# A change to a kernel

A Trainium2 kernel in raw Bass. Each change is traced through the code before it is run; then its result is given, and at the end why.

## The inputs

From the reference program:

~~~python
kernel_name = 'mk_vit_tower_d1_tok_img1024_r4_8afc2c'
~~~

The reference program's inputs, by name, type and shape:

~~~text
x: float32 [64, 3, 96, 96]
L0_tok_ln1_w: float32 [768]
L0_tok_ln1_b: float32 [768]
L0_tok_lin_w: float32 [768, 256]
L0_tok_lin_b: float32 [256]
L0_tok_ln2_w: float32 [256]
L0_tok_ln2_b: float32 [256]
L0_tok_pos_embedding: float32 [1, 37, 256]
L0_tok_cls_token: float32 [1, 1, 256]
L0_attn_Wq: float32 [256, 256]
L0_attn_bq: float32 [256]
L0_attn_Wk: float32 [256, 256]
L0_attn_bk: float32 [256]
L0_attn_Wv: float32 [256, 256]
L0_attn_bv: float32 [256]
L0_attn_Wo: float32 [256, 256]
L0_attn_bo: float32 [256]
L0_ffn_Wg: float32 [256, 1024]
L0_ffn_bg: float32 [1024]
L0_ffn_Wu: float32 [256, 1024]
L0_ffn_bu: float32 [1024]
L0_ffn_Wd: float32 [1024, 256]
L0_ffn_bd: float32 [256]
L0_ffn_Wq: float32 [256, 512]
L0_ffn_keys: float32 [4, 64, 2, 64]
L0_ffn_down_embed: float32 [1024, 256]
L0_ffn_up_embed: float32 [1024, 256]
~~~

## The kernel

This version passes the check below. Parts that the changes do not touch are left out, as marked.

~~~python
from contextlib import ExitStack
import concourse.bass as bass
from concourse import mybir
F32 = mybir.dt.float32
F32R = mybir.dt.float32r
BF16 = mybir.dt.bfloat16
ALU = mybir.AluOpType
ACT = mybir.ActivationFunctionType
AX = mybir.AxisListType.X
B, CH, IMG, P = 64, 3, 96, 16
NP_ = (IMG // P) ** 2
S = NP_ + 1
PD = P * P * CH
D = 256
H, DK = 16, 16
G = 3
R = G * S
C = R + 1
NA = -(-B // G)
KP = PD // 128
KD = D // 128
HC = H // KD
HB = H // 4
N = B * S
NB = -(-N // 128)
F = 1024
KF = F // 128
PH, NK, RET = 4, 64, 64
NE = 1024
XR = NE // NK
T8 = 8
EPS = 1e-5
BIG = 65536.0
def late(t, n):
    return not isinstance(t, int) or t >= n
def steps(engine, body, n, ahead, behind):
    first = -ahead
    lo = 4
    hi = n - ahead
    hi -= (hi - lo) % 2
    for t in range(first, lo):
        body(t // 2, t % 2, lambda k, t=t: 0 <= t + k < n)
    with engine.Fori(lo // 2, hi // 2) as j:
        for u in (0, 1):
            body(j, u, lambda k: True)
    for t in range(hi, n + behind):
        body(t // 2, t % 2, lambda k, t=t: 0 <= t + k < n)
def tile_at(j, u, k):
    q = u + k
    return 2 * j + q, j + q // 2, q % 2
def vit_tower(nc, I, out, h1_dram):
    with ExitStack() as ctx:
        def sb(name, shape, dt=F32):
            return ctx.enter_context(nc.sbuf_tensor(name, shape, dt))
        def sem(name):
            return ctx.enter_context(nc.semaphore(name))
# ... lines 57 to 113 left out
        pos_zero = sem("pos_zero")
        phase_a_ready = sem("phase_a_ready")
        h1_stored = [sem("h1_stored0"), sem("h1_stored1")]
        h_loaded = [sem("h_loaded0"), sem("h_loaded1")]
        simw_ps = sem("simw_ps")
        simw_ready = sem("simw_ready")
        stf = sb("stf", [128, 2, 6])
        mvf = sb("mvf", [128, 2, 2])
        vef = sb("vef", [128, 1])
        rstdf = sb("rstdf", [128, 2])
        hf = sb("hf", [128, D])
        hfT = sb("hfT", [128, KD, 128])
        hfT_hi = sb("hfT_hi", [128, KD, 128], F32R)
        hfT_lo = sb("hfT_lo", [128, KD, 128], F32R)
        sims = sb("sims", [128, 2, 2, PH, NK])
        def ps(name, shape):
            return ctx.enter_context(nc.psum_tensor(name, shape, F32))
        ps_x = ps("ps_x", [128, 512])
        ps_yl = ps("ps_yl", [128, 2, 512])
        ps_y = ps_yl[:, 0, :]
        ps_l = ps_yl[:, 1, :]
        ps_o = ps("ps_o", [128, 512])
        ps_s = ps("ps_s", [128, 4, 512])
        ps_m, ps_e, ps_out = ps_x, ps_yl, ps_o
        ps_g = ps_s[:, 0:2, :]
        ps_u = ps_s[:, 2:4, :]
        names = ("stf_ready mvf_ready vef_ready rstdf_ready hf_ready hxb_ready hfT_ps hfT_ready hi_ready lo_ready "
                 "sim_ps sims_ready e_ps e_tanh gate_ps up_ps gate_ready gate_t_ready up_ready "
                 "silu_ready top_ready grid_ready best_ready rel_ready negm_ready erel_ready z_ready "
                 "rz_ready pair_ready exp_ready epair_ready picked_ready act_ready hid_ready "
                 "coef_ready half_ready sum_ready coefT_ps wT_ready out_ps res_ready "
                 "const_ready neg_mean_ready shift_ready stored0 stored1").split()
        q = {n: sem("b_" + n) for n in names}
        def by_feature(pe, ps, w, ms):
            for m in ms:
                for k in range(KD):
                    i = pe.matmul(ps[:, m // 4, (m % 4) * 128:(m % 4 + 1) * 128],
                                  w[:, k, m * 128:(m + 1) * 128], hfT[:, k, :], start=k == 0, stop=k == KD - 1)
            return i
        def sim_products(pe):
            for k in range(KD):
                pe.matmul(ps_m[:, :], hfT_hi[:, k, :], simw_lo[:, k, :], start=k == 0, stop=False)
                pe.matmul(ps_m[:, :], hfT_hi[:, k, :], simw_hi[:, k, :], start=False, stop=False)
                i = pe.matmul(ps_m[:, :], hfT_lo[:, k, :], simw_hi[:, k, :], start=False, stop=k == KD - 1)
            return i
        with ExitStack() as ca:
            def sa(name, shape, dt=F32):
                return ca.enter_context(nc.sbuf_tensor(name, shape, dt))
            lin_f = sa("lin_f", [128, KP, D])
            lin_hi = sa("lin_hi", [128, KP, D], F32R)
            lin_lo = sa("lin_lo", [128, KP, D], F32R)
            xin = sa("xin", [C, 2, PD])
            xn = sa("xn", [C, 2, PD])
            st1 = sa("st1", [C, 2, 12])
            st2 = sa("st2", [C, 2, 6])
            st3 = sa("st3", [C, 2, 6])
            mv1 = sa("mv1", [C, 2, 2])
            mv2 = sa("mv2", [C, 2, 2])
            mv3 = sa("mv3", [C, 2, 2])
            ve = sa("ve", [C, 3, 1])
            rstd = sa("rstd", [C, 3, 2])
# ... lines 175 to 200 left out
            x_loaded = [ctx.enter_context(nc.semaphore(f"x_loaded{u}")) for u in (0, 1)]
# ... lines 202 to 207 left out
            ve_ready = [ctx.enter_context(nc.semaphore(f"ve_ready{k}")) for k in range(3)]
# ... lines 209 to 275 left out
                def load_x(t, j, u):
                    if late(t, 2):
                        sp.wait_ge(xn_ready, t - 1)
                    sp.dma_start(xin[:, u, :], I["x"][t, :, :]).then_inc(x_loaded[u], 16)
                def store(t, j, u):
                    sp.wait_ge(h1_ready, t + 1)
                    if isinstance(t, int) and t == NA - 1:
                        new = B - (NA - 1) * G
                        sp.dma_start(h1_dram[(B - new) * S:B * S, :],
                                     h1[R - new * S:R, u, :]).then_inc(h1_stored[u], 16)
                    else:
                        sp.dma_start(h1_dram[bass.ds(t * R, R), :], h1[0:R, u, :]).then_inc(h1_stored[u], 16)
                def body(j, u, has):
                    if has(4) and late(tile_at(j, u, 4)[0], 4):
                        load_x(*tile_at(j, u, 4))
                    if has(-1):
                        store(*tile_at(j, u, -1))
                    if has(1) and not has(2):
                        for v in (0, 1):
                            sp.wait_ge(h1_stored[v], 16 * (2 - v))
                        for v in (0, 1):
                            sp.dma_start(hx[:, v, :], h1_dram[v * 128:(v + 1) * 128, :]).then_inc(h_loaded[v], 16)
# ... lines 298 to 332 left out
                def make_rstd(k, t, var, dst):
                    pool.tensor_tensor(ve[:, k, :], var, eps[0:C, :], ALU.add).then_inc(ve_ready[k], 1)
                    pool.wait_ge(ve_ready[k], t + 1)
                    return pool.tensor_tensor(dst, ve[:, k, :], mhalf[0:C, :], ALU.pow)
# ... lines 337 to 384 left out
            def _(dve):
                dve.memset(v_aug[:, :, :, :], 1.0).then_inc(heads_ready, 1)
                def fold_gain():
                    dve.wait_ge(w_lin, n_loads_lin)
                    dve.tensor_tensor(lin_f[:, :, :], lin_w[:, :, :],
                                      ln1_w[:, :].unsqueeze(2).to_broadcast([128, KP, D]),
                                      ALU.mult).then_inc(fold_ready, 1)
                    dve.wait_ge(lin_hi_ready, 1)
                    dve.tensor_tensor(lin_lo[:, :, :], lin_f[:, :, :], lin_hi[:, :, :],
                                      ALU.subtract).then_inc(lin_lo_ready, 1)
                def bf16_masks():
                    dve.wait_ge(w_a, n_loads_a)
                    dve.tensor_copy(mask_b[:, :], mask_f[:, :]).then_inc(mask_ready, 1)
                def fold_bias():
                    bf16_masks()
                    dve.wait_ge(bias_ps, 1)
                    dve.tensor_tensor(lin_bias[:, :], ps_o[0:C, 0:D], lin_bias[:, :], ALU.add).then_inc(bias_ready, 1)
                    dve.wait_ge(bias_ready, 1)
                def positions():
                    dve.wait_ge(w_b, n_loads_rows)
                    dve.tensor_tensor(pos_add[:, :], pos_add[:, :], pos[:, :], ALU.add).then_inc(pos_ready, 1)
                    dve.wait_ge(pos_ready, 1)
                def head_masks():
                    dve.wait_ge(w_a, n_loads_a)
                    dve.tensor_copy(headmask_b[:, :, :],
                                    headmask[:, :].unsqueeze(2).to_broadcast([128, HC, C])).then_inc(heads_ready, 1)
                    dve.wait_ge(heads_ready, 2)
                def aggregate(ready, mv, st, done, t, u):
                    if isinstance(t, int):
                        dve.wait_ge(ready, t + 1)
                    dve.bn_aggr(mv[:, u, :], st[:, u, :]).then_inc(done, 1)
                def normaliser(t, j, u):
                    if not isinstance(t, int):
                        dve.wait_ge(st2_ready, t + 3)
                    dve.wait_ge(pv_ps, t + 1)
                    pv = ps_o[0:C, 0:H * (DK + 1)].rearrange("p (h d) -> p h d", h=H)
                    dve.reciprocal(rden[:, :], pv[:, :, DK]).then_inc(rden_ready, 1)
                def normalise(t, j, u):
                    dve.wait_ge(rden_ready, t + 1)
                    pv = ps_o[0:C, 0:H * (DK + 1)].rearrange("p (h d) -> p h d", h=H)
                    dve.tensor_tensor(o[:, :].rearrange("p (h d) -> p h d", h=H), pv[:, :, 0:DK],
                                      rden[:, :].unsqueeze(2).to_broadcast([C, H, DK]),
                                      ALU.mult).then_inc(o_ready, 1)
                def row_max(t, j, u):
                    for b in range(4):
                        dve.wait_ge(s_ps, 4 * t + b + 1)
                        dve.tensor_reduce(mx[:, b * HB:(b + 1) * HB],
                                          ps_s[0:C, b, 0:HB * C].rearrange("p (h k) -> p h k", h=HB),
                                          AX, ALU.max).then_inc(max_ready, 1)
                def residual(t, j, u):
                    dve.wait_ge(wo_ps, t + 1)
                    dve.wait_ge(hb_ready, t + 1)
                    if late(t, 2):
                        dve.wait_ge(h1_stored[u], 16 * j)
                    dve.tensor_tensor(h1[:, u, :], ps_o[0:C, 0:D], hb[:, u, :], ALU.add).then_inc(h1_ready, 1)
                def stats1(t, j, u):
                    dve.wait_ge(x_loaded[u], 16 * (j + 1))
                    dve.bn_stats(st1[:, u, 0:6], xin[:, u, 0:PD // 2])
                    dve.bn_stats(st1[:, u, 6:12], xin[:, u, PD // 2:PD]).then_inc(st1_ready, 1)
                def norm1_first():
                    dve.wait_ge(rstd1_ready, 1)
                    dve.tensor_scalar(xn[:, 0, :], xin[:, 0, :], mv1[:, 0, 0:1], rstd[:, 0, 0:1],
                                      ALU.subtract, ALU.mult).then_inc(xn_ready, 1)
                    fold_gain()
                def embed(t, j, u):
                    if not late(t, 1):
                        fold_bias()
                    dve.wait_ge(lin_ps, t + 1)
                    dve.tensor_tensor(y[:, :], ps_l[0:C, 0:D], lin_bias[:, :], ALU.add).then_inc(y_ready, 1)
                    dve.wait_ge(y_ready, t + 1)
                    dve.bn_stats(st2[:, u, :], y[:, :]).then_inc(st2_ready, 1)
                def split_xT(t, j, u, part):
                    ks, ps = ((slice(0, 4), ps_x), (slice(4, KP), ps_y))[part]
                    n = ks.stop - ks.start
                    dve.wait_ge(xT_hi_ready, t + 1)
                    if late(t, 1):
                        dve.wait_ge(lin_ps, t)
                    if part == 1 and not isinstance(t, int):
                        dve.wait_ge(st3_ready, t)
                    dve.tensor_tensor(xT_lo[:, ks, :], ps[:, 0:n * C].rearrange("p (k c) -> p k c", k=n),
                                      xT_hi[:, ks, :], ALU.subtract).then_inc(xT_ready, 1)
                def layer_norm2(t, j, u):
                    dve.wait_ge(rstd2_ready, t + 1)
                    dve.tensor_scalar(yn[:, :], y[:, :], mv2[:, u, 0:1], rstd[:, 1, u:u + 1],
                                      ALU.subtract, ALU.mult).then_inc(yn_ready, 1)
                def weigh(t, j, u):
                    if not late(t, 1):
                        positions()
                    dve.wait_ge(yn_ready, t + 1)
                    dve.tensor_tensor(yw[:, :], yn[:, :], ln2_w[:, :], ALU.mult).then_inc(yw_ready, 1)
                def tokens(t, j, u):
                    dve.wait_ge(yw_ready, t + 1)
                    dve.tensor_tensor(h[:, u, :], yw[:, :], pos_add[:, :], ALU.add).then_inc(h_ready, 1)
                    dve.wait_ge(h_ready, t + 1)
                    dve.bn_stats(st3[:, u, :], h[:, u, :]).then_inc(st3_ready, 1)
                def norm3(t, j, u):
                    dve.wait_ge(rstd3_ready, t + 1)
                    dve.tensor_scalar(hn[:, :], h[:, u, :], mv3[:, u, 0:1], rstd[:, 2, u:u + 1],
                                      ALU.subtract, ALU.mult).then_inc(hn_ready, 1)
                def copy_hnT(t, j, u):
                    dve.wait_ge(hnT_ps, t + 1)
                    dve.tensor_copy(hnT[:, :, :],
                                    ps_y[:, 0:KD * C].rearrange("p (k c) -> p k c", k=KD)).then_inc(hnT_ready, 1)
                def values(t, j, u):
                    if not late(t, 1):
                        head_masks()
                    dve.wait_ge(v_ps, t + 1)
                    if not isinstance(t, int):
                        dve.wait_ge(st1_ready, t + 3)
                    dve.tensor_tensor(v_aug[:, u, :, 0:DK],
                                      ps_o[0:C, 0:D].rearrange("p (h d) -> p h d", h=H),
                                      bv[:, :].rearrange("p (h d) -> p h d", h=H), ALU.add).then_inc(v_ready, 1)
                def expand_k(t, j, u):
                    dve.wait_ge(kb_ready, t + 1)
                    for c in range(KD):
                        i = dve.tensor_tensor(k_exp[:, c, :, :], kTb[:, c, :].unsqueeze(1).to_broadcast([128, HC, C]),
                                              headmask_b[:, :, :], ALU.mult)
                    i.then_inc(kexp_ready, 1)
                def expand_q(t, j, u):
                    dve.wait_ge(qk_ready, t + 1)
                    for c in range(KD):
                        i = dve.tensor_tensor(q_exp[:, c, :, :], qT[:, c, :].unsqueeze(1).to_broadcast([128, HC, C]),
                                              headmask[:, :].unsqueeze(2).to_broadcast([128, HC, C]), ALU.mult)
                    i.then_inc(qexp_ready, 1)
                def first_of_phase_b():
                    dve.wait_ge(h_loaded[0], 16)
                    dve.bn_stats(stf[:, 0, :], hx[:, 0, :]).then_inc(q["stf_ready"], 1)
                    dve.wait_ge(q["stf_ready"], 1)
                    dve.bn_aggr(mvf[:, 0, :], stf[:, 0, :]).then_inc(q["mvf_ready"], 1)
                    dve.wait_ge(q["rstdf_ready"], 1)
                    dve.tensor_scalar(hf[:, :], hx[:, 0, :], mvf[:, 0, 0:1], rstdf[:, 0:1],
                                      ALU.subtract, ALU.mult).then_inc(q["hf_ready"], 1)
                    dve.wait_ge(simw_hi_ready, 1)
                    dve.tensor_tensor(simw_lo[:, :, :], simw[:, :, :], simw_hi[:, :, :],
                                      ALU.subtract).then_inc(simw_ready, 1)
                    dve.wait_ge(q["hi_ready"], 1)
                    dve.wait_ge(q["hfT_ready"], 1)
                    dve.tensor_tensor(hfT_lo[:, :, :], hfT[:, :, :], hfT_hi[:, :, :],
                                      ALU.subtract).then_inc(q["lo_ready"], 1)
                    dve.wait_ge(h_loaded[1], 16)
                    dve.bn_stats(stf[:, 1, :], hx[:, 1, :]).then_inc(q["stf_ready"], 1)
                    dve.wait_ge(q["stf_ready"], 2)
                    dve.bn_aggr(mvf[:, 1, :], stf[:, 1, :]).then_inc(q["mvf_ready"], 1)
                    dve.wait_ge(q["rstdf_ready"], 2)
                    dve.wait_ge(q["hfT_ps"], 1)
                    dve.tensor_scalar(hf[:, :], hx[:, 1, :], mvf[:, 1, 0:1], rstdf[:, 1:2],
                                      ALU.subtract, ALU.mult).then_inc(q["hf_ready"], 1)
                def body(j, u, has):
                    t1, u1 = tile_at(j, u, 1)[::2]
                    t3, u3 = tile_at(j, u, 3)[::2]
                    if has(1):
                        embed(*tile_at(j, u, 1))
                    if has(-1):
                        normaliser(*tile_at(j, u, -1))
                    if has(1):
                        aggregate(st2_ready, mv2, st2, mv2_ready, t1, u1)
                    if has(-1):
                        normalise(*tile_at(j, u, -1))
                    if has(0):
                        row_max(*tile_at(j, u, 0))
                    if has(1):
                        layer_norm2(*tile_at(j, u, 1))
                    if has(2):
                        split_xT(*tile_at(j, u, 2), 0)
                    if has(1):
                        weigh(*tile_at(j, u, 1))
                        tokens(*tile_at(j, u, 1))
                    if has(2):
                        split_xT(*tile_at(j, u, 2), 1)
                    if has(1):
                        aggregate(st3_ready, mv3, st3, mv3_ready, t1, u1)
                    if has(-1):
                        residual(*tile_at(j, u, -1))
                    if has(0) and not has(1):
# ... lines 559 to 576 left out
            def _(act):
                def copy_xT(t, j, u):
                    act.wait_ge(xT_ps, t + 1)
                    if late(t, 1):
                        act.wait_ge(lin_ps, t)
                    act.activation(xT_hi[:, 0:4, :], ps_x[:, 0:4 * C].rearrange("p (k c) -> p k c", k=4), ACT.Copy)
                    act.activation(xT_hi[:, 4:KP, :], ps_y[:, 0:2 * C].rearrange("p (k c) -> p k c", k=2),
                                   ACT.Copy).then_inc(xT_hi_ready, 1)
                    if late(t, 1) and not late(t, 2):
                        act.wait_ge(simw_ps, 1)
                        act.activation(simw[:, :, :], ps_s[:, 0:KD, :], ACT.Copy)
                        act.activation(simw_hi[:, :, :], ps_s[:, 0:KD, :], ACT.Copy).then_inc(simw_hi_ready, 1)
                def norm1(t, j, u):
                    act.wait_ge(shift1_ready, t + 1)
                    if late(t, 2):
                        act.wait_ge(xT_ps, t - 1)
                    act.activation(xn[:, u, :], xin[:, u, :], ACT.Identity, bias=shift1[:, u:u + 1],
                                   scale=rstd[:, 0, u:u + 1]).then_inc(xn_ready, 1)
                def copy_oT(t, j, u):
                    act.wait_ge(oT_ps, t + 1)
                    act.activation(oT[:, :, :], ps_o[:, 0:KD * C].rearrange("p (k c) -> p k c", k=KD),
                                   ACT.Copy).then_inc(oT_ready, 1)
                def exp_scores(t, j, u):
                    for b in range(4):
                        act.wait_ge(st_ps, 4 * t + b + 1)
                        i = act.activation(pT[:, b * HB:(b + 1) * HB, :],
                                           ps_s[0:C, b, 0:HB * C].rearrange("p (h q) -> p h q", h=HB),
                                           ACT.Exp, scale=float(DK) ** -0.5)
                    i.then_inc(p_ready, 1)
# ... lines 606 to 653 left out
                act.activation(sims[:, 0, :, :, :].rearrange("p a b c -> p (a b c)"), ps_m[:, :],
                               ACT.Copy).then_inc(q["sims_ready"], 1)
            @block.tensor
            def _(pe):
                def bias_product():
                    pe.wait_ge(rep_ready, 1)
                    for k in range(KP):
                        i = pe.matmul(ps_o[0:C, 0:D], ln1_b_rep[:, k, :], lin_w[:, k, :],
                                      start=k == 0, stop=k == KP - 1)
                    i.then_inc(bias_ps, 1)
# ... lines 664 to 677 left out
                def transpose_o(t, j, u):
                    pe.wait_ge(o_ready, t + 1)
                    for k in range(KD):
                        i = pe.transpose(ps_o[:, k * C:(k + 1) * C], o[:, k * 128:(k + 1) * 128], ident[0:C, 0:C])
                    i.then_inc(oT_ps, 1)
# ... lines 683 to 696 left out
                def project_o(t, j, u):
                    pe.wait_ge(oT_ready, t + 1)
                    for k in range(KD):
                        i = pe.matmul(ps_o[0:C, 0:D], oT[:, k, :], wo[:, k, :], start=k == 0, stop=k == KD - 1)
                    i.then_inc(wo_ps, 1)
                def scores(t, j, u):
                    pe.wait_ge(qexp_ready, t + 1)
                    for b in range(4):
                        c, s0 = b // 2, (b % 2) * HB
                        pe.wait_ge(max_ready, 4 * t + b + 1)
                        pe.matmul(ps_s[0:C, b, 0:HB * C], kT[:, c, :], q_exp[:, c, s0:s0 + HB, :],
                                  start=True, stop=False)
                def transpose_hn(t, j, u, has_next):
                    if has_next:
                        pe.wait_ge(xT_ready, 2 * t + 4)
                    pe.wait_ge(hn_ready, t + 1)
                    for k in range(KD):
                        i = pe.transpose(ps_y[:, k * C:(k + 1) * C], hn[:, k * 128:(k + 1) * 128], ident[0:C, 0:C])
                    i.then_inc(hnT_ps, 1)
                def shift(t, j, u):
                    for b in range(4):
                        if b % 2 == 0:
                            pe.wait_ge(diag_ready, 2 * t + b // 2 + 1)
                        pe.matmul(ps_s[0:C, b, 0:HB * C], sum_lhs[:, :], diag[:, b * HB:(b + 1) * HB, :],
                                  start=False, stop=True).then_inc(st_ps, 1)
                def project_v(t, j, u):
                    pe.wait_ge(hnT_ready, t + 1)
                    if not late(t, 1):
                        pe.wait_ge(w_a, n_loads_a)
                        pe.wait_ge(bias_ready, 1)
                    if late(t, 2):
                        pe.wait_ge(h1_ready, t - 1)
                    for k in range(KD):
                        i = pe.matmul(ps_o[0:C, 0:D], hnT[:, k, :], wv[:, k, :], start=k == 0, stop=k == KD - 1)
                    i.then_inc(v_ps, 1)
                def project(w, ps, m, done):
                    for k in range(KD):
                        i = pe.matmul(ps[:, m * C:(m + 1) * C], w[:, k, m * 128:(m + 1) * 128], hnT[:, k, :],
                                      start=k == 0, stop=k == KD - 1)
                    if m == KD - 1:
                        i.then_inc(done, 1)
                def fold_similarities():
                    pe.wait_ge(w_sim, 32)
                    for k in range(KD):
                        for n in range(2 * PH):
                            i = pe.matmul(ps_s[:, k, n * NK:(n + 1) * NK], wqf[:, n, k * 128:(k + 1) * 128],
                                          keys[:, n, :], start=True, stop=True)
                    i.then_inc(simw_ps, 1)
                def transpose_first():
                    pe.wait_ge(q["hf_ready"], 1)
                    for k in range(KD):
                        i = pe.transpose(ps_m[:, k * 128:(k + 1) * 128], hf[:, k * 128:(k + 1) * 128], ident[:, :])
                    i.then_inc(q["hfT_ps"], 1)
                def linear(t, k):
                    if k == 0:
                        pe.wait_ge(xT_ready, 2 * t + 2)
                        if late(t, 1):
                            pe.wait_ge(y_ready, t)
                        else:
                            pe.wait_ge(lin_lo_ready, 1)
                    pe.matmul(ps_l[0:C, 0:D], xT_hi[:, k, :], lin_lo[:, k, :], start=k == 0, stop=False)
                    pe.matmul(ps_l[0:C, 0:D], xT_hi[:, k, :], lin_hi[:, k, :], start=False, stop=False)
                    i = pe.matmul(ps_l[0:C, 0:D], xT_lo[:, k, :], lin_hi[:, k, :], start=False, stop=k == KP - 1)
                    if k == KP - 1:
                        i.then_inc(lin_ps, 1)
# ... lines 762 to 815 left out
                def body_after(j, u, has):
                    last = tile_at(j, u, -1)
                    pe.wait_ge(q["hi_ready"], 1)
                    pe.wait_ge(q["lo_ready"], 1)
                    pe.wait_ge(simw_ready, 1)
                    sim_products(pe).then_inc(q["sim_ps"], 1)
                    transpose_o(*last)
                    by_feature(pe, ps_g, wg, range(KF)).then_inc(q["gate_ps"], 1)
                    project_o(*last)
                    by_feature(pe, ps_u, wu, range(KF)).then_inc(q["up_ps"], 1)
                steps(pe, body, NA, 3, 0)
                body_after(NA // 2, NA % 2, None)
        with ExitStack() as cb:
            def sbb(name, shape, dt=F32):
                return cb.enter_context(nc.sbuf_tensor(name, shape, dt))
            hxb = sbb("hxb", [128, 2, D])
            gate = sbb("gate", [128, 2, KF, 128])
            gate_t = sbb("gate_t", [128, 2, KF, 128])
            upp = sbb("upp", [128, 2, KF, 128])
            act_a = sbb("act_a", [128, KF, 128])
            hid = sbb("hid", [128, KF, 128])
            de_t = sbb("de_t", [128, NE // 128, 128])
            silu2 = sbb("silu2", [128, NE // 128, 128])
            top = sbb("top", [128, 2, PH, T8])
            grid = sbb("grid", [128, PH, T8, T8])
            best = sbb("best", [128, PH, T8])
            rel = sbb("rel", [128, PH, T8])
            erel = sbb("erel", [128, PH, T8])
            neg_m = sbb("neg_m", [128, PH])
            zsum = sbb("zsum", [128, PH])
            rz = sbb("rz", [128, PH])
            pair = sbb("pair", [128, PH, XR, NK])
            epair = sbb("epair", [128, PH, XR, NK])
            picked = sbb("picked", [128, PH])
            picked_sum = sbb("picked_sum", [128, 1])
            heads_one = sbb("heads_one", [128, 1])
            neg_mean = sbb("neg_mean", [128, 1])
            shift = sbb("shift", [128, 1])
            coef = sbb("coef", [128, 2, NE])
            wT = sbb("wT", [128, NE // 128, 128])
            res = sbb("res", [128, 2, D])
            stored = [q["stored0"], q["stored1"]]
            block = cb.enter_context(nc.Block())
            def rows_at(t):
                return N - 128 if isinstance(t, int) and t == NB - 1 else t * 128
            @block.sync
            def _(sp):
                def load_h(t, j, u):
                    if late(t, 2):
                        sp.wait_ge(q["hf_ready"], t - 1)
                        sp.wait_ge(q["hxb_ready"], t - 1)
                    sp.dma_start(hx[:, u, :], h1_dram[bass.ds(rows_at(t), 128), :]).then_inc(h_loaded[u], 16)
                def store(t, j, u):
                    sp.wait_ge(q["res_ready"], t + 1)
                    new = N - (NB - 1) * 128 if isinstance(t, int) and t == NB - 1 else 128
                    sp.dma_start(out[bass.ds(rows_at(t) + 128 - new, new), :],
                                 res[128 - new:128, u, :]).then_inc(stored[u], 16)
                def body(j, u, has):
                    if has(3) and late(tile_at(j, u, 3)[0], 2):
                        load_h(*tile_at(j, u, 3))
                    if has(-1):
                        store(*tile_at(j, u, -1))
# ... lines 878 to 881 left out
            def _(pool):
                pool.memset(heads_one[:, :], float(PH)).then_inc(q["const_ready"], 1)
                def body(j, u, has):
                    if has(1):
                        t, _, tu = tile_at(j, u, 1)
                        pool.wait_ge(h_loaded[tu], 16 * (tile_at(j, u, 1)[1] + 1))
                        if late(t, 2):
                            pool.wait_ge(q["res_ready"], t - 1)
                        pool.tensor_tensor(hxb[:, tu, :], hx[:, tu, :], bd[:, :], ALU.add).then_inc(q["hxb_ready"], 1)
                    if has(2) and late(tile_at(j, u, 2)[0], 2):
                        t, _, tu = tile_at(j, u, 2)
                        pool.wait_ge(q["mvf_ready"], t + 1)
                        pool.tensor_tensor(neg_mean[:, :], mvf[:, tu, 0:1], minus_one[:, :],
                                           ALU.mult).then_inc(q["neg_mean_ready"], 1)
                        pool.tensor_tensor(vef[:, :], mvf[:, tu, 1:2], eps[:, :], ALU.add).then_inc(q["vef_ready"], 1)
                        pool.wait_ge(q["vef_ready"], t + 1)
                        pool.tensor_tensor(rstdf[:, tu:tu + 1], vef[:, :], mhalf[:, :],
# ... lines 899 to 902 left out
                        pool.tensor_tensor(shift[:, :], neg_mean[:, :], rstdf[:, tu:tu + 1],
                                           ALU.mult).then_inc(q["shift_ready"], 1)
                steps(pool, body, NB, 2, 1)
            @block.vector
            def _(dve):
                dve.wait_ge(q["const_ready"], 1)
                def stats(t, j, u):
                    dve.wait_ge(h_loaded[u], 16 * (j + 1))
                    dve.bn_stats(stf[:, u, :], hx[:, u, :]).then_inc(q["stf_ready"], 1)
                def aggregate(t, j, u):
                    if isinstance(t, int):
                        dve.wait_ge(q["stf_ready"], t + 1)
                    dve.bn_aggr(mvf[:, u, :], stf[:, u, :]).then_inc(q["mvf_ready"], 1)
                def split_hfT(t, j, u):
                    dve.wait_ge(q["hi_ready"], t + 1)
                    if late(t, 1):
                        dve.wait_ge(q["sim_ps"], t)
                    dve.tensor_tensor(hfT_lo[:, :, :], hfT[:, :, :], hfT_hi[:, :, :],
                                      ALU.subtract).then_inc(q["lo_ready"], 1)
                def expert_silu(t, j, u):
                    if late(t, 1):
                        dve.wait_ge(q["wT_ready"], t)
                    dve.wait_ge(q["e_tanh"], t + 1)
                    dve.scalar_tensor_tensor(silu2[:, :, :].rearrange("p a b -> p (a b)"),
                                             de_t[:, :, :].rearrange("p a b -> p (a b)"), 1.0,
                                             ps_e[:, :, :].rearrange("p a b -> p (a b)"),
                                             ALU.add, ALU.mult).then_inc(q["silu_ready"], 1)
                def top_keys(t, j, u):
                    if isinstance(t, int):
                        dve.wait_ge(q["sims_ready"], t + 1)
                    for p in range(2):
                        for n in range(PH):
                            i = dve.max(top[:, p, n, :], sims[:, u, p, n, :])
                    i.then_inc(q["top_ready"], 1)
                def top_pairs(t, j, u):
                    dve.wait_ge(q["top_ready"], t + 1)
                    dve.tensor_tensor(grid[:, :, :, :],
                                      top[:, 0, :, :].unsqueeze(3).to_broadcast([128, PH, T8, T8]),
                                      top[:, 1, :, :].unsqueeze(2).to_broadcast([128, PH, T8, T8]),
                                      ALU.add).then_inc(q["grid_ready"], 1)
                def best_pairs(t, j, u):
                    for n in range(PH):
                        i = dve.max(best[:, n, :], grid[:, n, :, :].rearrange("p a b -> p (a b)"))
                    i.then_inc(q["best_ready"], 1)
                def relative(t, j, u):
                    dve.wait_ge(q["best_ready"], t + 1)
                    dve.tensor_scalar(neg_m[:, :], best[:, :, 0], -1.0, None, ALU.mult).then_inc(q["negm_ready"], 1)
                    dve.tensor_tensor(rel[:, :, :], best[:, :, :],
                                      best[:, :, 0:1].to_broadcast([128, PH, T8]),
                                      ALU.subtract).then_inc(q["rel_ready"], 1)
                def normaliser(t, j, u):
                    dve.wait_ge(q["erel_ready"], t + 1)
                    dve.tensor_reduce(zsum[:, :], erel[:, :, :], AX, ALU.add).then_inc(q["z_ready"], 1)
                    dve.wait_ge(q["z_ready"], t + 1)
                    dve.reciprocal(rz[:, :], zsum[:, :]).then_inc(q["rz_ready"], 1)
                def pair_sums(t, j, u, n):
                    if n == 0:
                        dve.wait_ge(q["grid_ready"], t + 1)
                    dve.tensor_tensor(pair[:, n, :, :],
                                      sims[:, u, 0, n, 0:XR].unsqueeze(2).to_broadcast([128, XR, NK]),
                                      sims[:, u, 1, n, :].unsqueeze(1).to_broadcast([128, XR, NK]),
                                      ALU.add).then_inc(q["pair_ready"], 1)
                def pick(t, j, u, n):
                    dve.wait_ge(q["epair_ready"], PH * t + n + 1)
                    dve.scalar_tensor_tensor(pair[:, n, :, :].rearrange("p a b -> p (a b)"),
                                             pair[:, n, :, :].rearrange("p a b -> p (a b)"), best[:, n, T8 - 1:T8],
                                             epair[:, n, :, :].rearrange("p a b -> p (a b)"),
                                             ALU.is_ge, ALU.mult, accum_out=picked[:, n:n + 1]).then_inc(q["picked_ready"], 1)
                def add_heads(t, j, u, n):
                    dve.wait_ge(q["picked_ready"], PH * t + n + 2)
                    if n and not isinstance(t, int):
                        dve.wait_ge(q["sims_ready"], t + 2)
                    a, b, done = (n, n + 1, q["half_ready"] if n else q["coef_ready"])
                    dve.tensor_tensor(coef[:, n // 2, :], pair[:, a, :, :].rearrange("p a b -> p (a b)"),
                                      pair[:, b, :, :].rearrange("p a b -> p (a b)"), ALU.add).then_inc(done, 1)
                def rest_of(t, j, u):
                    dve.wait_ge(q["picked_ready"], PH * t + PH)
                    dve.tensor_reduce(picked_sum[:, :], picked[:, :], AX, ALU.add).then_inc(q["sum_ready"], 1)
                def add_rest(t, j, u):
                    dve.wait_ge(q["half_ready"], t + 1)
                    dve.wait_ge(q["sum_ready"], t + 1)
                    dve.scalar_tensor_tensor(coef[:, 1, NE - 1:NE], coef[:, 1, NE - 1:NE], picked_sum[:, 0:1],
                                             heads_one[:, :], ALU.subtract, ALU.add).then_inc(q["coef_ready"], 1)
                def weights(t, j, u):
                    dve.wait_ge(q["coefT_ps"], t + 1)
                    dve.wait_ge(q["silu_ready"], t + 1)
                    if late(t, 1):
                        dve.wait_ge(q["out_ps"], t)
                    dve.scalar_tensor_tensor(wT[:, :, :].rearrange("p a b -> p (a b)"),
                                             silu2[:, :, :].rearrange("p a b -> p (a b)"), 0.5,
                                             ps_g[:, :, :].rearrange("p a b -> p (a b)"),
                                             ALU.mult, ALU.mult).then_inc(q["wT_ready"], 1)
                def mlp_a(t, j, u):
                    if not isinstance(t, int):
                        dve.wait_ge(q["stf_ready"], t + 3)
                    dve.wait_ge(q["gate_t_ready"], t + 1)
                    dve.scalar_tensor_tensor(act_a[:, :, :], gate_t[:, u, :, :], 1.0, gate[:, u, :, :],
                                             ALU.add, ALU.mult).then_inc(q["act_ready"], 1)
                def mlp_b(t, j, u):
                    dve.wait_ge(q["act_ready"], t + 1)
                    dve.wait_ge(q["up_ready"], t + 1)
                    if late(t, 1):
                        dve.wait_ge(q["out_ps"], t)
                    dve.scalar_tensor_tensor(hid[:, :, :], act_a[:, :, :], 0.5, upp[:, u, :, :],
                                             ALU.mult, ALU.mult).then_inc(q["hid_ready"], 1)
                def result(t, j, u):
                    dve.wait_ge(q["hxb_ready"], t + 1)
                    dve.wait_ge(q["out_ps"], t + 1)
                    if late(t, 2):
                        dve.wait_ge(stored[u], 16 * j)
                    dve.tensor_tensor(res[:, u, :], ps_out[:, 0:D], hxb[:, u, :], ALU.add).then_inc(q["res_ready"], 1)
                def body(j, u, has):
                    now, nxt, prv = tile_at(j, u, 0), tile_at(j, u, 1), tile_at(j, u, -1)
                    second = tile_at(j, u, 2)
                    norm_second = has(2) and late(second[0], 2)
                    if has(0):
                        top_keys(*now)
                    if has(-1):
                        weights(*prv)
                    if has(0):
                        top_pairs(*now)
                        pair_sums(*now, 0)
                        best_pairs(*now)
                        relative(*now)
                        pair_sums(*now, 1)
                    if has(1) and late(nxt[0], 1):
                        split_hfT(*nxt)
                    if has(0):
                        normaliser(*now)
                        expert_silu(*now)
                        pair_sums(*now, 2)
                        pair_sums(*now, 3)
                    if has(-1):
                        result(*prv)
                    if norm_second:
                        stats(*second)
                    if has(0):
                        mlp_a(*now)
                    if norm_second:
                        aggregate(*second)
                    if has(0):
                        pick(*now, 0)
                        mlp_b(*now)
                        pick(*now, 1)
                        pick(*now, 2)
                        add_heads(*now, 0)
# ... lines 1049 to 1054 left out
            def _(act):
                def copy_hfT(t, j, u):
                    act.wait_ge(q["hfT_ps"], t + 1)
                    act.activation(hfT[:, :, :], ps_m[:, 0:D].rearrange("p (k c) -> p k c", k=KD),
                                   ACT.Copy).then_inc(q["hfT_ready"], 1)
                    act.activation(hfT_hi[:, :, :], ps_m[:, 0:D].rearrange("p (k c) -> p k c", k=KD),
                                   ACT.Copy).then_inc(q["hi_ready"], 1)
                def norm(t, j, u):
                    act.wait_ge(q["shift_ready"], t - 1)
                    act.wait_ge(q["hfT_ps"], t)
                    act.activation(hf[:, :], hx[:, u, :], ACT.Identity, bias=shift[:, 0:1],
                                   scale=rstdf[:, u:u + 1]).then_inc(q["hf_ready"], 1)
                def copy_sims(t, j, u):
                    act.wait_ge(q["sim_ps"], t + 1)
                    act.activation(sims[:, u, :, :, :].rearrange("p a b c -> p (a b c)"), ps_m[:, :],
                                   ACT.Copy).then_inc(q["sims_ready"], 1)
                def gates(t, j, u):
                    act.wait_ge(q["gate_ps"], t + 1)
                    for m in range(KF):
                        i = act.activation(gate[:, u, m, :], ps_g[:, m // 4, (m % 4) * 128:(m % 4 + 1) * 128],
                                           ACT.Identity, bias=bg[:, m:m + 1])
                    i.then_inc(q["gate_ready"], 1)
                    act.wait_ge(q["gate_ready"], t + 1)
                    act.activation(gate_t[:, u, :, :], gate[:, u, :, :], ACT.Tanh, scale=0.5).then_inc(q["gate_t_ready"], 1)
                def ups(t, j, u):
                    act.wait_ge(q["up_ps"], t + 1)
                    for m in range(KF):
                        i = act.activation(upp[:, u, m, :], ps_u[:, m // 4, (m % 4) * 128:(m % 4 + 1) * 128],
                                           ACT.Identity, bias=bu[:, m:m + 1])
                    i.then_inc(q["up_ready"], 1)
                def expert_tanh(t, j, u):
                    act.wait_ge(q["e_ps"], t + 1)
                    if late(t, 1):
                        act.wait_ge(q["silu_ready"], t)
                    act.activation(de_t[:, :, :].rearrange("p a b -> p (a b)"),
                                   ps_e[:, :, :].rearrange("p a b -> p (a b)"), ACT.Tanh, scale=0.5).then_inc(q["e_tanh"], 1)
                def exp_best(t, j, u):
                    act.wait_ge(q["rel_ready"], t + 1)
                    act.activation(erel[:, :, :], rel[:, :, :], ACT.Exp).then_inc(q["erel_ready"], 1)
                def shares(t, j, u, n):
                    act.wait_ge(q["negm_ready"], t + 1)
                    act.wait_ge(q["pair_ready"], PH * t + n + 1)
                    act.activation(epair[:, n, :, :], pair[:, n, :, :], ACT.Exp,
                                   bias=neg_m[:, n:n + 1]).then_inc(q["exp_ready"], 1)
                    act.wait_ge(q["exp_ready"], PH * t + n + 1)
                    act.wait_ge(q["rz_ready"], t + 1)
                    act.activation(epair[:, n, :, :], epair[:, n, :, :], ACT.Copy,
                                   scale=rz[:, n:n + 1]).then_inc(q["epair_ready"], 1)
# ... lines 1103 to 1131 left out
            def _(pe):
                def transpose_h(t, j, u):
                    pe.wait_ge(q["hf_ready"], t + 1)
                    if late(t, 1):
                        pe.wait_ge(q["sims_ready"], t)
                    for k in range(KD):
                        i = pe.transpose(ps_m[:, k * 128:(k + 1) * 128], hf[:, k * 128:(k + 1) * 128], ident[:, :])
                    i.then_inc(q["hfT_ps"], 1)
                def similarities(t, j, u):
                    pe.wait_ge(q["hfT_ready"], t + 1)
                    pe.wait_ge(q["lo_ready"], t + 1)
                    sim_products(pe).then_inc(q["sim_ps"], 1)
                def experts(t, j, u):
                    pe.wait_ge(q["silu_ready"], t)
                    by_feature(pe, ps_e, down, range(KF)).then_inc(q["e_ps"], 1)
                def gate_up(t, j, u):
                    if late(t, 2):
                        pe.wait_ge(q["wT_ready"], t - 1)
                    else:
                        pe.wait_ge(q["gate_ready"], t)
                    by_feature(pe, ps_g, wg, range(KF)).then_inc(q["gate_ps"], 1)
                    pe.wait_ge(q["up_ready"], t)
                    by_feature(pe, ps_u, wu, range(KF)).then_inc(q["up_ps"], 1)
                def mlp_out(t, j, u):
                    pe.wait_ge(q["hid_ready"], t + 1)
                    if late(t, 1):
                        pe.wait_ge(q["res_ready"], t)
                    for m in range(KF):
                        pe.matmul(ps_out[:, 0:D], hid[:, m, :], wd[:, m, :], start=m == 0, stop=False)
                def transpose_coef(t, j, u, has_next):
                    if has_next:
                        pe.wait_ge(q["gate_ready"], t + 2)
                    for half in range(2):
                        pe.wait_ge(q["coef_ready"], 2 * t + half + 1)
                        for m in range(NE // 128):
                            i = pe.matmul(ps_g[:, m // 4, (m % 4) * 128:(m % 4 + 1) * 128],
                                          coef[:, half, m * 128:(m + 1) * 128], ident[:, :],
                                          start=half == 0 and m % 4 == 0, stop=half == 1 and m % 4 == 3,
                                          is_transpose=True)
                    i.then_inc(q["coefT_ps"], 1)
                def experts_out(t, j, u):
                    pe.wait_ge(q["wT_ready"], t + 1)
                    for m in range(NE // 128):
                        i = pe.matmul(ps_out[:, 0:D], wT[:, m, :], up[:, m, :], start=False, stop=m == NE // 128 - 1)
                    i.then_inc(q["out_ps"], 1)
# ... lines 1177 to 1194 left out
_WEIGHTS = None
def kernel(**inputs):
# ... lines 1197 to 1200 left out
    def rows(w):
        return np.ascontiguousarray(w.reshape(-1, 128, w.shape[1]).transpose(1, 0, 2))
    def cols(b):
        return np.ascontiguousarray(b.reshape(-1, 128).T)
# ... lines 1205 to 1217 left out
    mask = np.concatenate([
        np.concatenate([ones, image_q]), np.concatenate([ones, image]),
        np.tile(np.concatenate([far, near_k]), (1, HB)), np.tile(np.concatenate([far, near_q]), (1, HB)),
# ... lines 1221 to 1243 left out
    args = {k[3:]: nc.dram_tensor(k, v.shape, F32, kind="ExternalInput").ap() for k, v in feeds.items()}
    out = nc.dram_tensor("out", (N, D), F32, kind="ExternalOutput").ap()
    h1_dram = nc.dram_tensor("h1_dram", (N, D), F32, kind="Internal").ap()
# ... lines 1247 to 1250 left out
~~~

## The check

Each version is built for the chip and then run in the instruction-level simulator with its race detector on. The run must end, and the outputs must be finite and agree with the reference within bounds. A version can fail by a data race, a semaphore race, a deadlock, NaN or inf, wrong values, a read of memory that it has not written, or a refusal by the build. The simulator fills memory that was never written with NaN and refuses most reads of bytes that still belong to an earlier tile.

## Change 1, to the kernel above

~~~diff
--- before.py
+++ after.py
@@ -126,6 +126,11 @@
         hfT_hi = sb("hfT_hi", [128, KD, 128], F32R)
         hfT_lo = sb("hfT_lo", [128, KD, 128], F32R)
         sims = sb("sims", [128, 2, 2, PH, NK])
+        top = sb("top", [128, 2, PH, T8])
+        grid = sb("grid", [128, PH, T8, T8])
+        best = sb("best", [128, PH, T8])
+        rel = sb("rel", [128, PH, T8])
+        neg_m = sb("neg_m", [128, PH])
         def ps(name, shape):
             return ctx.enter_context(nc.psum_tensor(name, shape, F32))
         ps_x = ps("ps_x", [128, 512])
@@ -156,6 +161,29 @@
                 pe.matmul(ps_m[:, :], hfT_hi[:, k, :], simw_hi[:, k, :], start=False, stop=False)
                 i = pe.matmul(ps_m[:, :], hfT_lo[:, k, :], simw_hi[:, k, :], start=False, stop=k == KD - 1)
             return i
+        def top_keys(dve, t, j, u):
+            if isinstance(t, int):
+                dve.wait_ge(q["sims_ready"], t + 1)
+            for p in range(2):
+                for n in range(PH):
+                    i = dve.max(top[:, p, n, :], sims[:, u, p, n, :])
+            i.then_inc(q["top_ready"], 1)
+        def top_pairs(dve, t, j, u):
+            dve.wait_ge(q["top_ready"], t + 1)
+            dve.tensor_tensor(grid[:, :, :, :],
+                              top[:, 0, :, :].unsqueeze(3).to_broadcast([128, PH, T8, T8]),
+                              top[:, 1, :, :].unsqueeze(2).to_broadcast([128, PH, T8, T8]),
+                              ALU.add).then_inc(q["grid_ready"], 1)
+        def best_pairs(dve, t, j, u):
+            for n in range(PH):
+                i = dve.max(best[:, n, :], grid[:, n, :, :].rearrange("p a b -> p (a b)"))
+            i.then_inc(q["best_ready"], 1)
+        def relative(dve, t, j, u):
+            dve.wait_ge(q["best_ready"], t + 1)
+            dve.tensor_scalar(neg_m[:, :], best[:, :, 0], -1.0, None, ALU.mult).then_inc(q["negm_ready"], 1)
+            dve.tensor_tensor(rel[:, :, :], best[:, :, :],
+                              best[:, :, 0:1].to_broadcast([128, PH, T8]),
+                              ALU.subtract).then_inc(q["rel_ready"], 1)
         with ExitStack() as ca:
             def sa(name, shape, dt=F32):
                 return ca.enter_context(nc.sbuf_tensor(name, shape, dt))
@@ -506,6 +534,12 @@
                         i = dve.tensor_tensor(q_exp[:, c, :, :], qT[:, c, :].unsqueeze(1).to_broadcast([128, HC, C]),
                                               headmask[:, :].unsqueeze(2).to_broadcast([128, HC, C]), ALU.mult)
                     i.then_inc(qexp_ready, 1)
+                def best_of_phase_b():
+                    top_keys(dve, 0, 0, 0)
+                    top_pairs(dve, 0, 0, 0)
+                    dve.wait_ge(q["grid_ready"], 1)
+                    best_pairs(dve, 0, 0, 0)
+                    relative(dve, 0, 0, 0)
                 def first_of_phase_b():
                     dve.wait_ge(h_loaded[0], 16)
                     dve.bn_stats(stf[:, 0, :], hx[:, 0, :]).then_inc(q["stf_ready"], 1)
@@ -540,6 +574,8 @@
                         aggregate(st2_ready, mv2, st2, mv2_ready, t1, u1)
                     if has(-1):
                         normalise(*tile_at(j, u, -1))
+                    if has(-1) and not has(0):
+                        best_of_phase_b()
                     if has(0):
                         row_max(*tile_at(j, u, 0))
                     if has(1):
@@ -836,12 +872,7 @@
             hid = sbb("hid", [128, KF, 128])
             de_t = sbb("de_t", [128, NE // 128, 128])
             silu2 = sbb("silu2", [128, NE // 128, 128])
-            top = sbb("top", [128, 2, PH, T8])
-            grid = sbb("grid", [128, PH, T8, T8])
-            best = sbb("best", [128, PH, T8])
-            rel = sbb("rel", [128, PH, T8])
             erel = sbb("erel", [128, PH, T8])
-            neg_m = sbb("neg_m", [128, PH])
             zsum = sbb("zsum", [128, PH])
             rz = sbb("rz", [128, PH])
             pair = sbb("pair", [128, PH, XR, NK])
@@ -927,29 +958,6 @@
                                              de_t[:, :, :].rearrange("p a b -> p (a b)"), 1.0,
                                              ps_e[:, :, :].rearrange("p a b -> p (a b)"),
                                              ALU.add, ALU.mult).then_inc(q["silu_ready"], 1)
-                def top_keys(t, j, u):
-                    if isinstance(t, int):
-                        dve.wait_ge(q["sims_ready"], t + 1)
-                    for p in range(2):
-                        for n in range(PH):
-                            i = dve.max(top[:, p, n, :], sims[:, u, p, n, :])
-                    i.then_inc(q["top_ready"], 1)
-                def top_pairs(t, j, u):
-                    dve.wait_ge(q["top_ready"], t + 1)
-                    dve.tensor_tensor(grid[:, :, :, :],
-                                      top[:, 0, :, :].unsqueeze(3).to_broadcast([128, PH, T8, T8]),
-                                      top[:, 1, :, :].unsqueeze(2).to_broadcast([128, PH, T8, T8]),
-                                      ALU.add).then_inc(q["grid_ready"], 1)
-                def best_pairs(t, j, u):
-                    for n in range(PH):
-                        i = dve.max(best[:, n, :], grid[:, n, :, :].rearrange("p a b -> p (a b)"))
-                    i.then_inc(q["best_ready"], 1)
-                def relative(t, j, u):
-                    dve.wait_ge(q["best_ready"], t + 1)
-                    dve.tensor_scalar(neg_m[:, :], best[:, :, 0], -1.0, None, ALU.mult).then_inc(q["negm_ready"], 1)
-                    dve.tensor_tensor(rel[:, :, :], best[:, :, :],
-                                      best[:, :, 0:1].to_broadcast([128, PH, T8]),
-                                      ALU.subtract).then_inc(q["rel_ready"], 1)
                 def normaliser(t, j, u):
                     dve.wait_ge(q["erel_ready"], t + 1)
                     dve.tensor_reduce(zsum[:, :], erel[:, :, :], AX, ALU.add).then_inc(q["z_ready"], 1)
@@ -1015,21 +1023,30 @@
                     now, nxt, prv = tile_at(j, u, 0), tile_at(j, u, 1), tile_at(j, u, -1)
                     second = tile_at(j, u, 2)
                     norm_second = has(2) and late(second[0], 2)
-                    if has(0):
-                        top_keys(*now)
+                    best_due = has(0) and late(now[0], 1)
+                    if best_due:
+                        top_keys(dve, *now)
                     if has(-1):
                         weights(*prv)
-                    if has(0):
-                        top_pairs(*now)
+                    if best_due:
+                        top_pairs(dve, *now)
+                    if has(0):
                         pair_sums(*now, 0)
-                        best_pairs(*now)
-                        relative(*now)
+                    if has(0) and not best_due:
+                        split_hfT(*nxt)
+                        expert_silu(*now)
+                    if best_due:
+                        best_pairs(dve, *now)
+                        relative(dve, *now)
+                    if has(0):
                         pair_sums(*now, 1)
-                    if has(1) and late(nxt[0], 1):
+                    if has(1) and late(nxt[0], 2):
                         split_hfT(*nxt)
                     if has(0):
                         normaliser(*now)
+                    if best_due:
                         expert_silu(*now)
+                    if has(0):
                         pair_sums(*now, 2)
                         pair_sums(*now, 3)
                     if has(-1):
~~~

### Trace

1. Hunks in order.
 - `top`, `grid`, `best`, `rel`, `neg_m` become outer-scope tensors, allocated with `sb` before both phases.
 - `top_keys`, `top_pairs`, `best_pairs`, `relative` move out with `dve` as a parameter. They use `sims_ready`, `top_ready`, `grid_ready`, `best_ready`, `negm_ready` and `rel_ready`.
 - New `best_of_phase_b()` in phase A's vector stream runs the four for tile 0.
 - It is called under `has(-1) and not has(0)`, after `normalise`.
 - The five `sbb` tensors and the four old functions go from phase B.
 - In phase B's vector body, tile 0 skips those four, and `split_hfT(1)` and `expert_silu(0)` run right after `pair_sums(0,0)`. Later tiles are guarded by `best_due`.

2. How often does the new call run? NA = ceil(64/3) = 22, and the stream has `has(-1)` work, so the epilogue reaches t=22. For t=-3..3, `has(-1)` true implies `has(0)` true. In the Fori both lambdas return True, so `not has(0)` is False. At t=22, `has(-1)` tests 21 < 22 and `has(0)` tests 22 < 22. It runs exactly once.

3. Can the vector engine hang there on `dve.wait_ge(q["sims_ready"], 1)`? The increment is the scalar engine's final `act.activation(sims[:, 0, ...])`, fed by `sim_products(pe).then_inc(q["sim_ps"], 1)` in `body_after`. That needs `hi_ready`, `lo_ready` and `simw_ready`. The last two come from `first_of_phase_b`; its call site is unseen, the likely place being the `has(0) and not has(1)` branch, at t=21, one body earlier. The scalar engine must also finish `copy_oT(21)` first, if that sits in its steps. It waits for `oT_ps`, from `transpose_o(last)`, which waits for `o_ready` 22. `normalise(21)` gives that, and it stands before the new call. Had the call preceded `normalise`, this would be a cycle; it does not.

4. What now waits behind the call? `residual(21)`, which increments `h1_ready`. Its printed waiters are SP's `store` (t+1) and `project_v` with `h1_ready, t - 1`; the latter has no tile at 22 or beyond. SP's load of the first two `hx` tiles waits for early stores only (`16 * (2 - v)`). No printed instruction leading to `sims_ready` needs `h1_ready` 22. The scalar body is partly left out, so a wait there cannot be excluded, but none is shown.

5. Data order inside the new sequence. A read on the vector engine of what that engine has just written needs a wait or an explicit drain here, since the Trainium skill's Vector page says the automatic DRAIN after each op does not make a read-after-write safe.
 - `top_pairs` waits for `top_ready` 1, which is attached to the eighth `max`. In-order Vector execution puts the seven others before it.
 - `best_pairs` would read `grid` unsynchronised, because in phase B the wait sits in `pair_sums`. Here the added `dve.wait_ge(q["grid_ready"], 1)` supplies it.
 - `relative` waits for `best_ready` 1.

 Each dependency has its wait.

6. Who writes the moved buffers before phase B reads them? `exp_best(0)` waits for `rel_ready` 1 and reads the outer `rel`. `shares(0,n)` waits for `negm_ready` 1 and reads `neg_m`. `pick(0,n)` reads `best[:, n, 7]`, and the vector stream waited for `best_ready` 1 in phase A. All names resolve to the single outer tensors, since the `sbb` versions are gone. The tensors share no lifetime with phase A's inner allocations.

7. Semaphore counts. Phase A gives each of the six one increment (`sims_ready` already had it). Phase B's tile 1 therefore takes `top_ready` to 2 and waits for t+1 = 2. The last tile, t=18 (NB = ceil(2368/128) = 19), takes it to 19. In the Fori, `late(now[0], 1)` is True for a non-int, so every tile there runs all four. Tiles 1 to 3 and those after the Fori do so as ints. None is skipped or doubled.

8. Phase B vector body by hand.
 - At t=-1: `has(0)` is false and `late(0, 2)` is false, so no split.
 - At t=0: `best_due` is False. `pair_sums(0,0)` finds `grid_ready` 1 already met, and `sims[:, 0]` was ordered by the phase A wait. Then come `split_hfT(1)`, `expert_silu(0)`, `pair_sums(0,1)`, `normaliser(0)`, `pair_sums(0,2)` and `pair_sums(0,3)`.
 - At t=1: `split_hfT(2)` stands in its old place.
 - At t=18: `has(1)` is false.

 Tile 1's split occurs once, so `lo_ready` keeps its count.

9. Does the earlier `split_hfT(1)` race? It waits for `hi_ready` 2 and `sim_ps` 1. The first covers both scalar copies, as `hfT` is written before `hfT_hi` on that queue, and the second covers readers of old `hfT_lo`. `hi_ready` 2 needs `hfT_ps` 2, from `transpose_h(1)`, which needs `hf_ready` 2 and `sims_ready` 1, both set in phase A. It needs nothing that moved behind the split.

10. Does the earlier `expert_silu(0)` deadlock? It waits for `e_tanh` 1, from `expert_tanh(0)`, which needs `e_ps` 1 and no `silu_ready`. Now `pair_sums(0,1)` and `normaliser(0)` come after it. If the scalar stream issued `shares(0, ·)` before `expert_tanh(0)`, its `rz_ready` 1 wait would close a cycle. The order of that body is left out. `exp_best(0)` needs only `rel_ready`, already met, and the `gates` and `ups` helpers wait for products `body_after` issued. The cycle is not shown by any printed line.

11. Is a buffer reused too early? `silu2` at tile 0 is its first write. `ps_e` is overwritten only by `experts(1)`, which waits for `silu_ready` 1. `sims[:, 0]` is next written for tile 2, which needs `lo_ready` 3 from `split_hfT(2)`, still after tile 0's pair sums. `rel` is rewritten at tile 1 after `normaliser(0)` waited for `erel_ready` 1; `neg_m` after the tile's `epair_ready` waits in `pick`.

12. Space: phase A gains 256 + 1024 + 128 + 128 + 16 = 1552 bytes per partition; phase B gains nothing. The total cannot be formed from the printed lines, and the growth is small. Operands and engines of the moved instructions are unchanged.

13. Weighing: no printed line shows a fault. The riskiest new access is `best_pairs` reading `grid` in phase A, closed by the added `grid_ready` wait. The remaining doubt is the unseen scalar order between `shares` and `expert_tanh` for tile 0, a possible deadlock, and after it the unseen space total. The forecast is a pass.

Verdict before the run: it passes the check (chance of passing: 82 in 100).

### Result

The version passed the check.

## Why change 1 passed

A near version read memory that it had not written, or went out of bounds:

~~~text
RuntimeError: Attempt to read data for sbuf tensor pair (id: 109) accessed memory that's potentially conflicting with
  - hb (line 189, 
~~~

From that version to this one:

~~~diff
--- before.py
+++ after.py
@@ -1031,5 +1031,9 @@
                     if best_due:
                         top_pairs(dve, *now)
+                    if has(0):
                         pair_sums(*now, 0)
+                    if has(0) and not best_due:
+                        split_hfT(*nxt)
+                        expert_silu(*now)
                     if best_due:
                         best_pairs(dve, *now)
@@ -1037,9 +1041,11 @@
                     if has(0):
                         pair_sums(*now, 1)
-                    if has(1) and late(nxt[0], 1):
+                    if has(1) and late(nxt[0], 2):
                         split_hfT(*nxt)
                     if has(0):
                         normaliser(*now)
+                    if best_due:
                         expert_silu(*now)
+                    if has(0):
                         pair_sums(*now, 2)
                         pair_sums(*now, 3)
~~~

Phase B must still run every per-tile operation that phase A did not take over. `best_of_phase_b` does the top, grid, best and `rel` work for tile 0, but never `pair_sums`. The passing version therefore puts `pair_sums(*now, 0)` under `if has(0):`, outside `best_due`, which is False at tile 0.

In the near version that call stands under `if best_due:` after `top_pairs`, so nothing writes `pair[:, 0]` for tile 0 before it is read. `pair_sums(0, 1)` still increments `pair_ready` to 1, and `shares(0, 0)` waits only for `PH * t + n + 1` = 1. It is the likely first reader: the message names a read of `pair` that conflicts with `hb`, another tensor in those bytes, but not the instruction. The count is met by another slice's write. Had the read been let through, only three increments would come before `shares(0, 3)` wants 4, a likely stall (not run).

The rule comes from the check: most reads of bytes that still belong to an earlier tile are refused. The moved `split_hfT(1)` and `expert_silu(0)` are also run exactly once, by `not best_due` and then by `late(nxt[0], 2)` and `best_due`.

On a chip. No chip run of this version is shown, and a pass in the simulator leaves that open.

The trace in hindsight. The forecast was right. Step 8 decided it: it lists `pair_sums(0,0)` to `(0,3)` at tile 0, one `split_hfT(1)` and one `expert_silu(0)`. It did not name `pair_sums(0,0)` as the risk; the last step chose `grid` instead, whose wait is a real need too.

Step 6 is false: "share no lifetime with phase A's inner allocations". The five tensors come from `sb` and stay allocated throughout phase A beside the `sa` tensors; separate bytes keep them safe.

Steps 3, 4, 9 and 10 rest on left-out lines: the call of `first_of_phase_b` and the scalar order. Step 11 needs `pick(0,3)`, whose call is unseen. The pass settles the doubts on deadlock in step 10 and space in step 12 for the build and simulator.

When one tile's work is moved to an earlier phase and its old calls are put under a guard, list each call under that guard and check that the earlier phase, or another branch, really does it for that tile; a counting semaphore can be met by another slice's write.
